# A change to a kernel

A Trainium2 kernel in raw Bass for eight cores. Each change is traced through the code before it is run; then its result is given, and at the end why.

## The inputs

From the reference program:

~~~python
kernel_name = 'mk_xattn_seq_d4_seqx_r4_e0c585'
~~~

The reference program's inputs, by name, type and shape, before any split over the cores:

~~~text
x: float32 [8, 256, 256]
ctx_1024: float32 [8, 256, 256]
mask_Bx1x1xS2_if1: int32 [8, 1, 1, 256]
mask_Bx1xSxS2_if1: int32 [8, 1, 256, 256]
L0_xattn_sa_wq: float32 [256, 256]
L0_xattn_sa_bq: float32 [256]
L0_xattn_sa_wk: float32 [256, 256]
L0_xattn_sa_bk: float32 [256]
L0_xattn_sa_wv: float32 [256, 256]
L0_xattn_sa_bv: float32 [256]
L0_xattn_sa_wo: float32 [256, 256]
L0_xattn_sa_bo: float32 [256]
L0_xattn_ca_wq: float32 [256, 256]
L0_xattn_ca_bq: float32 [256]
L0_xattn_ca_wk: float32 [256, 256]
L0_xattn_ca_bk: float32 [256]
L0_xattn_ca_wv: float32 [256, 256]
L0_xattn_ca_bv: float32 [256]
L0_xattn_ca_wo: float32 [256, 256]
L0_xattn_ca_bo: float32 [256]
L0_xattn_ffn_w1: float32 [1024, 256]
L0_xattn_ffn_b1: float32 [1024]
L0_xattn_ffn_w2: float32 [256, 1024]
L0_xattn_ffn_b2: float32 [256]
L0_xattn_ln1_g: float32 [256]
L0_xattn_ln1_b: float32 [256]
L0_xattn_ln2_g: float32 [256]
L0_xattn_ln2_b: float32 [256]
L0_xattn_ln3_g: float32 [256]
L0_xattn_ln3_b: float32 [256]
L1_xattn_e_wq: float32 [256, 256]
L1_xattn_e_wk: float32 [256, 256]
L1_xattn_e_wv: float32 [256, 256]
L1_xattn_e_wm: float32 [256, 256]
L1_xattn_e_w1: float32 [256, 512]
L1_xattn_e_w2: float32 [512, 256]
L1_xattn_e_g1: float32 [256]
L1_xattn_e_b1: float32 [256]
L1_xattn_e_g2: float32 [256]
L1_xattn_e_b2: float32 [256]
L1_xattn_d_wq0: float32 [256, 256]
L1_xattn_d_wk0: float32 [256, 256]
L1_xattn_d_wv0: float32 [256, 256]
L1_xattn_d_wm0: float32 [256, 256]
L1_xattn_d_wq1: float32 [256, 256]
L1_xattn_d_wk1: float32 [256, 256]
L1_xattn_d_wv1: float32 [256, 256]
L1_xattn_d_wm1: float32 [256, 256]
L1_xattn_d_w1: float32 [256, 512]
L1_xattn_d_w2: float32 [512, 256]
L1_xattn_d_g0: float32 [256]
L1_xattn_d_b0: float32 [256]
L1_xattn_d_g1: float32 [256]
L1_xattn_d_b1: float32 [256]
L1_xattn_d_g2: float32 [256]
L1_xattn_d_b2: float32 [256]
L2_xattn_sa_ln_g: float32 [256]
L2_xattn_sa_ln_b: float32 [256]
L2_xattn_sa_in_w: float32 [768, 256]
L2_xattn_sa_in_b: float32 [768]
L2_xattn_sa_out_w: float32 [256, 256]
L2_xattn_sa_out_b: float32 [256]
L2_xattn_ca_q_ln_g: float32 [256]
L2_xattn_ca_q_ln_b: float32 [256]
L2_xattn_ca_kv_ln_g: float32 [256]
L2_xattn_ca_kv_ln_b: float32 [256]
L2_xattn_ca_in_w: float32 [768, 256]
L2_xattn_ca_in_b: float32 [768]
L2_xattn_ca_out_w: float32 [256, 256]
L2_xattn_ca_out_b: float32 [256]
L2_xattn_moe_ln_g: float32 [256]
L2_xattn_moe_ln_b: float32 [256]
L2_xattn_router_w: float32 [8, 256]
L2_xattn_router_b: float32 [8]
L2_xattn_e_fc1_w: float32 [8, 1024, 256]
L2_xattn_e_fc1_b: float32 [8, 1024]
L2_xattn_e_fc2_w: float32 [8, 256, 1024]
L2_xattn_e_fc2_b: float32 [8, 256]
L3_xattn_mmha_wq: float32 [256, 256]
L3_xattn_mmha_wq_b: float32 [256]
L3_xattn_mmha_wk: float32 [256, 256]
L3_xattn_mmha_wk_b: float32 [256]
L3_xattn_mmha_wv: float32 [256, 256]
L3_xattn_mmha_wv_b: float32 [256]
L3_xattn_mmha_wo: float32 [256, 256]
L3_xattn_mmha_wo_b: float32 [256]
L3_xattn_mha_wq: float32 [256, 256]
L3_xattn_mha_wq_b: float32 [256]
L3_xattn_mha_wk: float32 [256, 256]
L3_xattn_mha_wk_b: float32 [256]
L3_xattn_mha_wv: float32 [256, 256]
L3_xattn_mha_wv_b: float32 [256]
L3_xattn_mha_wo: float32 [256, 256]
L3_xattn_mha_wo_b: float32 [256]
L3_xattn_ln1_g: float32 [256]
L3_xattn_ln1_b: float32 [256]
L3_xattn_ln2_g: float32 [256]
L3_xattn_ln2_b: float32 [256]
L3_xattn_ln3_g: float32 [256]
L3_xattn_ln3_b: float32 [256]
L3_xattn_ffn_w1: float32 [256, 1024]
L3_xattn_ffn_b1: float32 [1024]
L3_xattn_ffn_w2: float32 [1024, 256]
L3_xattn_ffn_b2: float32 [256]
~~~

## The kernel

This version passes the check below. Parts that the changes do not touch are left out, as marked.

~~~python
from contextlib import ExitStack
import numpy as np
import concourse.bass as bass
from concourse import mybir
F32 = mybir.dt.float32
F32R = mybir.dt.float32r
BF16 = mybir.dt.bfloat16
I32 = mybir.dt.int32
U32 = mybir.dt.uint32
ALU = mybir.AluOpType
ACT = mybir.ActivationFunctionType
AX = mybir.AxisListType
P = 128
B = 8
S = 256
D = 256
NT = S // P
NF = D // P
H = 16
DH = D // H
G = P // (2 * DH)
NE = 8
FE = 1024
EPS = 1e-5
SCALE = DH ** -0.5
# ... lines 26 to 36 left out
UNITS = ["L0s", "L0c", "L0f1", "L0f2", "L1e", "L1ef", "L1s", "L1c", "L1df", "L2s", "L2c"] + \
# ... lines 38 to 67 left out
for _n, _k in [(n, NF) for n in COLS] + [("L0_xattn_ffn_b1", 8), ("L3_xattn_ffn_b1", 8),
                                         ("experts", NE * FE // P), ("router_w", NF * NE), ("router_b", NE),
                                         ("iota", NE), ("key_ones", 1), ("query_ones", 1), ("even", 1), ("odd", 1), ("heads", 2 * 2 * G), ("ident", P),
                                         ("blocks", LB)]:
    COFF[_n] = _o
# ... lines 73 to 90 stand in the diff
    "L1df": dict(front=12, turned=3),
    "L3f": dict(front=14, turned=4),
    "start": 10,
    "Experts": dict(front=18, turned=4, logits=6),
# ... lines 95 to 99 left out
        self.sem, self.base = sem, base
    def at(self, k):
        return self.sem, self.base + k
class Core:
# ... lines 104 to 123 left out
        self.hi = [sb(f"w_hi{i}", [P, UNIT], F32R) for i in range(HI_SLOTS)]
        self.rows = [sb(f"rows{i}", [P, MAXROWS, D]) for i in range(ROW_SLOTS)]
        self.cols = sb("cols", [P, NCOLS])
        self.sel = sb("sel", [P, 4, G, P], F32R)
# ... lines 128 to 130 left out
        self.still = self.ident_bf[:, :].unsqueeze(1).broadcast_to([P, 2 * S // P, P])
        self.eps = sb("eps", [P, 1])
        self.exps, self.big = two_kinds("exps_sb", [P, 4 * UNIT])
        tile = lambda i: self.big[:, i * UNIT:(i + 1) * UNIT]
        self.qx = tile(0).rearrange("p (f g s) -> p f g s", f=NF, g=G)
        self.kx = [x.rearrange("p (f g s) -> p f g s", f=NF, g=G) for x in (tile(1), sb("kx_odd", [P, UNIT], F32R)[:, :])]
# ... lines 137 to 142 left out
        self.qh = sb("qh", [P, NF, S], F32R)
        self.ql = sb("ql", [P, NF, S], F32R)
        self.kh = sb("kh", [P, NF, S], F32R)
        self.kl = sb("kl", [P, NF, S], F32R)
        self.xh, self.xl = self.qh, self.ql
        self.vx = sb("vx", [P, NT, NF * G, 2, 2 * DH])
# ... lines 149 to 159 left out
        self.key_bias = sb("key_bias", [P, NT])
        self.key_row = sb("key_row", [1, S + P], F32R)
# ... lines 162 to 169 left out
        self.psum = ctx.enter_context(nc.psum_tensor("psum", [P, 8, 512], F32))
# ... lines 171 to 179 left out
    def keep_warm(self, pe, n, bank):
        for _ in range(n):
            pe.matmul(self.psum[:, bank, :], self.ident_bf[:, :], self.still,
                      start=True, stop=True)
# ... lines 184 to 188 left out
    def bank(self, i, a=2):
        return self.psum[:, i, :].rearrange("p (a n) -> p a n", a=a)
# ... lines 191 to 195 left out
    def unit(self, name):
        return self.ring[UINDEX[name] % RING]
    def unit_ready(self, name):
        i = UINDEX[name]
        return self.unit_in[i % RING].sem, 16 * (i // RING + 1)
# ... lines 201 to 205 left out
class Turn:
    BANKS = 0, 2
    def __init__(self, c, src, ready, out, ln=None, by_tile=True, takes=1):
        self.c, self.src, self.ready, self.out, self.ln = c, src, ready, out, ln
        self.behind = [NT - 1 - t if by_tile else 0 for t in range(NT)]
        self.turned = c.mark("turned", NF)
        self.taken_a = c.mark("turn_taken_act", takes)
        self.taken_v = c.mark("turn_taken_dve", takes)
    def tensor(self, pe):
        c = self.c
        ready, last = self.ready
        pe.wait_ge(*self.taken_a.at(0))
        pe.wait_ge(*self.taken_v.at(0))
        for t in range(NT):
            pe.wait_ge(ready, last - self.behind[t])
            for f in range(NF):
                m = pe.transpose(c.psum[:, self.BANKS[f], t * P:(t + 1) * P], self.src[:, t, f * P:(f + 1) * P], c.ident)
                if t == NT - 1:
                    m.then_inc(self.turned.sem, 1)
# ... lines 225 to 240 left out
    def done(self, eng):
        eng.wait_ge(*self.taken_a.at(1))
        eng.wait_ge(*self.taken_v.at(1))
class SplitTurn(Turn):
    def __init__(self, c, src, ready, ln=None):
        super().__init__(c, src, ready, c.xT, ln, takes=1 if ln else 0)
        self.hi_a, self.hi_v = c.mark("turn_hi_act", 1 if ln else NF), c.mark("turn_hi_dve", 1 if ln else 0)
        self.lo = c.mark("turn_lo", NF)
    def scalar(self, a):
# ... lines 250 to 256 left out
        for f in range(NF):
            a.wait_ge(*self.turned.at(f + 1))
            a.activation(c.xh[:, f, :], c.half(self.BANKS[f]), ACT.Copy).then_inc(self.hi_a.sem, 1)
    def vector(self, v):
        c = self.c
        if self.ln:
            v.wait_ge(*self.turned.at(NF))
# ... lines 264 to 266 left out
        for f in range(NF):
# ... lines 268 to 271 left out
            v.tensor_tensor(c.xl[:, f, :], self.out[:, f, :] if self.ln else c.half(self.BANKS[f]),
                            c.xh[:, f, :].bitcast(F32), ALU.subtract).then_inc(self.lo.sem, 1)
# ... lines 274 to 276 left out
    def done(self, pe):
        pe.wait_ge(*self.lo.at(NF))
class Rstd:
# ... lines 280 to 285 left out
    def stats_of(self, v, t, src):
        v.bn_stats(self.c.stats[:, t, :], src).then_inc(self.stats.sem, 1)
# ... lines 288 to 291 left out
    def scalar(self, a):
        c = self.c
        a.wait_ge(*self.mv.at(NT))
        a.activation(c.lnv[:, :], c.mv[:, :, 1], ACT.Ln, bias=c.eps[:, 0:1]).then_inc(self.lnv.sem, 1)
        a.wait_ge(*self.lnv.at(1))
        a.activation(c.rstd[:, :], c.lnv[:, :], ACT.Exp, scale=-0.5).then_inc(self.rstd.sem, 1)
class Norm:
    def __init__(self, c, src, ready):
        self.c, self.src, self.from_ = c, src, ready
# ... lines 301 to 319 left out
class Finish:
    def __init__(self, c, kind, layer, state, state_ready, bias, g):
        self.c, self.kind, self.layer, self.state, self.from_, self.bias, self.g = c, kind, layer, state, state_ready, bias, g
# ... lines 323 to 339 left out
    def vector(self, v):
# ... lines 341 to 348 left out
        src = out
        if self.kind == "post":
            src = [c.y[:, t, :] for t in range(NT)]
        for t in range(NT):
            v.wait_ge(*self.out_psum.at(t + 1))
            if self.kind == "post":
                v.tensor_tensor(src[t], out[t], c.xb[:, t, :], ALU.add).then_inc(self.yd.sem, 1)
# ... lines 356 to 364 left out
        for t in range(NT):
            last = c.row(self.layer, self.g + 1) if self.kind == "post" else c.xb[:, t, :]
# ... lines 367 to 376 left out
def project_tokens(c, pe, out, w, off, xT):
    for t in range(NT):
        for k in range(NF):
            a = off + k * D
            m = pe.matmul(out[:, t, :], xT[:, k, t * P:(t + 1) * P], w[:, a:a + D], start=k == 0, stop=k == NF - 1)
# ... lines 382 to 388 stand in the diff
    HALVES = 2
    UNITS = HALVES * NT
# ... lines 391 to 396 stand in the diff
        self.kvT, self.kv_ready = kvT if self.cross else c.xT, kv_ready
        n = self.BLOCKS
        mk = c.mark
        self.q_psum, self.k_psum, self.v_psum = mk("q_psum", NF), mk("k_psum", NF), mk("v_psum", 1)
        self.q_hi, self.q_lo, self.k_hi, self.k_lo = mk("q_hi", NF), mk("q_lo", NF), mk("k_hi", NF), mk("k_lo", NF)
# ... lines 402 to 408 stand in the diff
        self.neg_hi, self.neg_lo = mk("neg_hi", n), mk("neg_lo", n)
        self.neg_rows, self.guards = mk("neg_rows", n), mk("guards", n)
        self.keyed, self.exps = mk("keyed_scores", self.UNITS * n), mk("exps", self.UNITS * n)
        self.pv, self.weighted, self.sums_psum = mk("pv", n), mk("weighted", 1), mk("sums_psum", NF)
# ... lines 413 to 420 left out
        self.fill = None
        self.start = None
        self.next = None
        self.ahead = []
        self.zeros = None
        self.masks = {"self": (c.mask_q, c.mask_k), "causal": (c.causal_q, c.causal_k)}.get(mask)
    def queries_of(self, k):
        return slice(k * P if self.mask == "causal" else 0, S)
    def step(self, engine):
        if self.fill:
            next(self.fill[engine])
    def k_proj(self, pe, f):
        project_features(self.c, pe, self.c.half(self.K_BANK[f]), self.c.unit(self.name), NF * D, D, f, self.kvT
                         ).then_inc(self.k_psum.sem, 1)
# ... lines 435 to 474 stand in the diff
        if mask is not None:
            part = mask[:, tile, :] if self.mask == "self" else mask[:, :]
            at = slice(0, S) if self.mask == "self" else slice(tile * P, (tile + 1) * P)
# ... lines 478 to 487 stand in the diff
        elif n == 0:
            pe.wait_ge(*self.q_lo.at(NF))
            if self.cross:
# ... lines 491 to 501 stand in the diff
        seen = slice(0, (t + 1) * P if self.mask == "causal" else S)
        self.scores_of(pe, out, lambda x: c.qx[:, f, 2 * j + x, t * P:(t + 1) * P], lambda x: c.kx[i][:, f, 2 * j + x, :], mask, t, seen
                       ).then_inc(self.scores.sem, 1)
    def guard_rows(self, pe, b):
        c = self.c
        r = self.guard_row(b)
        pe.wait_ge(*self.guards.at(b))
        pe.wait_ge(*self.neg_lo.at(b + 1))
        for g in range(G):
            for t in range(NT):
                m = pe.transpose(self.guard_psum(b)[:, g, t * P:(t + 1) * P], c.negb[b % 2][:, t, g, :], c.ident_bf[:, :],
                                 tile_position=(0, r))
        m.then_inc(self.neg_rows.sem, 1)
    def guard_row(self, b):
        return HALF * self.block(b)[1] + GUARD
# ... lines 517 to 544 stand in the diff
        for g in range(G):
            q = self.queries_of(k)
            m = pe.matmul(self.pv_psum(b, 2 * DH * g)[:, q], c.vx[:, k, f * G + g, i, :],
                          c.e[b % 2][:, k, g, q], start=k == 0, stop=k == NT - 1, tile_position=(0, 2 * DH * g),
                          skip_group_check=True)
        if k == NT - 1:
            m.then_inc(self.pv.sem, 1)
    def pv_psum(self, b, row=None):
        rows = slice(0, P) if row is None else slice(row, row + 2 * DH)
# ... lines 554 to 557 left out
    def sums(self, pe, f, i):
        c = self.c
        if f == 0 and i == 0:
            pe.wait_ge(*self.weighted_even.at(1))
            pe.wait_ge(*self.picked.at(1))
        elif f == 0:
            pe.wait_ge(*self.weighted_odd.at(1))
        elif i == 0:
            pe.wait_ge(*self.picked.at(2))
        else:
            pe.wait_ge(*self.weighted.at(1))
        a = COFF["heads"] + i * 2 * G
        for t in range(NT):
            m = pe.matmul(self.sums_at(f)[:, t, i::2], c.pv_sb[:, f, i, t * P:(t + 1) * P], c.cols[:, a + i:a + 2 * G:2],
                          start=True, stop=True)
        if i:
            m.then_inc(self.sums_psum.sem, 1)
    def product(self, pe, f):
# ... lines 576 to 578 left out
        for t in range(NT):
            a = 3 * NF * D + f * D
            m = pe.matmul(c.half(2 * t), c.on[:, f, t * P:(t + 1) * P], w[:, a:a + D], start=f == 0, stop=f == NF - 1,
                          skip_group_check=True)
# ... lines 583 to 586 left out
    def spread_reciprocals(self, pe, f):
        c = self.c
        pe.wait_ge(*self.rcp_spread.at(f + 1))
        for t in range(NT):
            m = pe.matmul(c.psum[:, self.PV_BANK + f, S + t * P:S + (t + 1) * P],
                          c.rcp[:, f, t * P:(t + 1) * P], c.ident, start=True, stop=True)
        m.then_inc(self.rcp_psum.sem, 1)
    def context_keys(self, pe, f):
# ... lines 595 to 611 stand in the diff
            self.q_proj(pe, f)
            if not self.cross:
                self.k_proj(pe, f)
        if self.start:
# ... lines 616 to 710 stand in the diff
        a.wait_ge(*self.k_psum.at(f + 1))
        a.activation(c.kh[:, f, :], c.half(self.K_BANK[f]), ACT.Identity, bias=c.col(self.bk, f)).then_inc(self.k_hi.sem, 1)
    def q_split(self, a, f):
        c = self.c
        a.wait_ge(*self.q_psum.at(f + 1))
        a.activation(c.qh[:, f, :], c.half(self.Q_BANK[f]), ACT.Identity, bias=c.col(self.bq, f)).then_inc(self.q_hi.sem, 1)
    def k_stacked(self, a, f, i):
        c = self.c
        n = self.mine(f, self.cross)
        a.wait_ge(*self.k_sel.at(2 * f + n // 2))
        h = self.half(i)
        a.activation(c.kx[i][h, f, 0:n, :], self.stack_psum(self.SEL_K[f][0], n)[h], ACT.Identity, bias=c.col("key_ones")[h]
                     ).then_inc(self.kx_a.sem, 1)
    def k_second(self, a):
        c = self.c
        h = self.half(1)
        a.wait_ge(*self.k_sel.at(2))
        a.activation(c.kx[1][h, 0, :, :], self.stack_psum(self.SEL_K[0][0], G)[h], ACT.Identity, bias=c.col("key_ones")[h]
                     ).then_inc(self.kx_a.sem, 1)
    def half(self, i):
        return slice(HALF * i, HALF * (i + 1))
    def q_stacked(self, a, f):
        c = self.c
        n = self.mine(f, False)
        a.wait_ge(*self.q_sel.at(2 * f + n // 2))
        if self.mask == "keys":
            i = a.activation(c.qx[:, f, 0:n, :], self.stack_psum(self.SEL_Q[f][0], n), ACT.Identity, bias=c.col("query_ones"))
        else:
            i = a.activation(c.qx[:, f, 0:n, :], self.stack_psum(self.SEL_Q[f][0], n), ACT.Copy)
        i.then_inc(self.qx_a.sem, 1)
# ... lines 741 to 744 left out
    def scalar(self, a):
# ... lines 746 to 751 left out
        if self.cross:
            self.k_stacked(a, 0, 0)
        for f in range(NF):
            self.q_split(a, f)
            if not self.cross:
                self.k_split(a, f)
# ... lines 758 to 769 stand in the diff
            self.step("scalar")
# ... lines 771 to 787 stand in the diff
        self.fin.scalar(a)
    def take_guards(self, a, b):
        r = self.guard_row(b)
        a.wait_ge(*self.neg_rows.at(b + 1))
        a.activation(self.c.qx[r:r + 3, self.block(b)[0], :, :], self.guard_psum(b), ACT.Copy).then_inc(self.guards.sem, 1)
    def take_weighted(self, a):
        c = self.c
        a.wait_ge(*self.pv.at(self.BLOCKS))
        a.activation(c.pv_sb[:, 1, 1, :], self.pv_psum(self.BLOCKS - 1), ACT.Copy).then_inc(self.weighted.sem, 1)
    def k_rest(self, v, f):
        c = self.c
        v.wait_ge(*self.k_hi.at(f + 1))
        v.scalar_tensor_tensor(c.kl[:, f, :], c.half(self.K_BANK[f]), c.col(self.bk, f), c.kh[:, f, :].bitcast(F32),
                               ALU.add, ALU.subtract).then_inc(self.k_lo.sem, 1)
    def q_rest(self, v, f):
        c = self.c
# ... lines 804 to 819 stand in the diff
        v.wait_ge(*self.k_sel.at(2))
        v.tensor_scalar(c.kx[1][h, 0, :, :], self.stack_psum(self.SEL_K[0][0], G)[h], c.col("key_ones")[h], None, ALU.add
                        ).then_inc(self.kx_v.sem, 1)
    def stacked(self, v):
        c = self.c
        if not self.cross:
            h = self.half(0)
            v.wait_ge(*self.k_sel.at(2))
            v.tensor_scalar(c.kx[0][h, 0, 2:4, :], c.bank(self.SEL_K[0][1])[h], c.col("key_ones")[h], None, ALU.add
                            ).then_inc(self.kx_v.sem, 1)
        v.wait_ge(*self.q_sel.at(2))
# ... lines 831 to 834 left out
        i.then_inc(self.qx_v.sem, 1)
# ... lines 836 to 842 left out
    def take_odd(self, v):
        c = self.c
        v.wait_ge(*self.pv.at(self.BLOCKS - 1))
        v.tensor_copy(c.pv_sb[:, 0, 1, :], self.pv_psum(self.BLOCKS - 2)).then_inc(self.weighted_odd.sem, 1)
    def pick_odd(self, v, f):
        c = self.c
        if f:
            v.wait_ge(*self.weighted.at(1))
        else:
            v.wait_ge(*self.picked.at(1))
        src = c.pv_sb[:, f, 1, :] if f else self.pv_psum(self.BLOCKS - 2)
        v.scalar_tensor_tensor(c.picked[:, f, :], src, c.col("odd"), c.picked[:, f, :], ALU.mult, ALU.add
                               ).then_inc(self.picked.sem, 1)
    def reciprocals(self, v, f):
# ... lines 857 to 860 left out
        v.tensor_copy(c.rcp[:, f, :].rearrange("p (t h d) -> p t h d", t=NT, d=DH),
                      c.rcp_sums[:, f, :, :].unsqueeze(3).broadcast_to([P, NT, 2 * G, DH])).then_inc(self.rcp_spread.sem, 1)
# ... lines 863 to 867 left out
    def normalise(self, v):
        self.take_even(v)
        self.pick_even(v)
        self.take_odd(v)
# ... lines 872 to 896 stand in the diff
        for b in range(self.BLOCKS):
            neg, negb = c.neg[b % 2], c.negb[b % 2]
            for t in range(NT):
                for j in range(self.HALVES):
                    n = self.UNITS * b + self.HALVES * t + j
                    v.wait_ge(*self.scores.at(n + 1))
# ... lines 903 to 911 stand in the diff
            v.wait_ge(*self.neg_hi.at(b + 1))
            v.tensor_tensor(negb[:, :, :, 1], neg[:, :, :], negb[:, :, :, 0], ALU.subtract).then_inc(self.neg_lo.sem, 1)
            self.step("vector")
# ... lines 915 to 922 stand in the diff
        if self.start:
            self.start.double_context(pool)
        pool.wait_ge(*self.maxed.at(1))
        self.fin.gpsimd(pool)
        self.step("gpsimd")
        for layer, *which in self.ahead:
# ... lines 929 to 935 left out
class FeedForward:
    BANKS = (1, 3, 4, 5, 6, 7)
    def __init__(self, c, name, units, hi_slots, hidden, state, state_ready, b1, kind, bias, g, ln=None, full=None):
        self.full = c.hid if full is None else full
        self.hid_hi, self.hid_lo = c.tile(0), c.tile(3)
        self.banks = len(self.BANKS)
        self.place_left = None
        self.fill = None
        self.beside = None
        self.after = None
# ... lines 946 to 951 left out
        self.hi, self.lo = c.mark("hidden_hi", self.n), c.mark("hidden_lo", self.n)
# ... lines 953 to 960 left out
    def split_ahead(self, pool, m):
        c = self.c
        w = c.unit(self.units[m])
        hi, lo = self.weights(m)
        pool.wait_ge(*c.unit_ready(self.units[m]))
        if self.place_left:
            pool.wait_ge(*self.place_left[m])
        for x in range(PIECES):
            if x:
                pool.wait_ge(*self.w_lo.at(PIECES * m + x))
            pool.tensor_copy(hi[:, piece(x)], w[:, piece(x)]).then_inc(self.w_hi.sem, 1)
# ... lines 972 to 976 left out
    def tensor(self, pe):
# ... lines 978 to 986 left out
        for j in range(n):
            if j >= self.banks:
                pe.wait_ge(*self.taken(j - self.banks))
            out = c.half(self.BANKS[j % self.banks])
            columns = [slice(k * self.hidden + j * P, k * self.hidden + (j + 1) * P) for k in range(NF)]
# ... lines 992 to 1005 left out
        for j in range(n):
            if self.after and j == n - 1:
                self.after.turn_context(pe)
            pe.wait_ge(*self.lo.at(j + 1))
# ... lines 1010 to 1016 left out
    def scalar(self, a):
# ... lines 1018 to 1023 left out
        for j in range(self.n):
            a.wait_ge(*self.hid_psum.at(j + 1))
            bias = dict(bias=c.col(self.b1, j)) if self.b1 else {}
            src = c.half(self.BANKS[j % self.banks])
            a.activation(self.hid_hi[:, j, :], src, ACT.Relu, **bias).then_inc(self.hi.sem, 1)
            if j % 2 == 0:
                a.activation(self.full[:, j, :], src, ACT.Relu, **bias).then_inc(self.full_a.sem, 1)
# ... lines 1031 to 1035 left out
    def vector(self, v):
# ... lines 1037 to 1040 left out
        for j in range(self.n):
            if j % 2:
                v.wait_ge(*self.hi.at(j + 1))
                src = c.half(self.BANKS[j % self.banks])
# ... lines 1045 to 1061 left out
class LinearAttention:
# ... lines 1063 to 1066 left out
        self.next = None
        self.turn = Turn(c, state, state_ready, c.xT)
        self.cross = context is not None
# ... lines 1070 to 1077 left out
        self.v_psum, self.vo, self.kv_psum, self.bd = mk(kv + "v_psum", 1), mk(kv + "v", 1), mk(kv + "kv_psum", 1), mk(kv + "blocks", 1)
# ... lines 1079 to 1085 left out
        self.qT, self.kt, self.mT, self.vo_sb, self.bd_sb, self.kvT = c.rcp, c.on, c.y, c.vo, c.bd, c.xT
# ... lines 1087 to 1094 left out
    def v_proj(self, pe):
        project_tokens(self.c, pe, self.c.bank(self.V), self.c.unit(self.name), 2 * NF * D, self.kvT).then_inc(self.v_psum.sem, 1)
# ... lines 1097 to 1113 left out
    def tensor(self, pe):
# ... lines 1115 to 1149 left out
        for f in range(NF):
            pe.wait_ge(*(self.mt_a, self.mt_v)[f].at(1))
            for t in range(NT):
                a = 3 * NF * D + f * D
                m = pe.matmul(c.half(2 * t), self.mT[:, f, t * P:(t + 1) * P], w[:, a:a + D], start=f == 0, stop=f == NF - 1,
                              skip_group_check=True)
# ... lines 1156 to 1227 left out
class ContextNorm:
# ... lines 1229 to 1233 left out
        self.turned, self.taken = c.mark("normed_context_turned", 1), c.mark("normed_context_taken", NF)
# ... lines 1235 to 1242 left out
    def take(self, a):
        c = self.c
        a.wait_ge(*self.turned.at(1))
        for f in range(NF):
            a.activation(c.ctxnT[:, f, :], c.bank(self.BANK)[:, f, :], ACT.Identity, bias=c.col("L2_xattn_ca_kv_ln_b", f),
                         scale=c.col("L2_xattn_ca_kv_ln_g", f)).then_inc(self.taken.sem, 1)
# ... lines 1249 to 1257 left out
        self.psum, self.taken = mk("psum", self.STEPS), mk("taken", self.STEPS)
        self.exp, self.keys, self.queries = mk("exp", 2), mk("keys", 2), mk("queries", 2)
# ... lines 1260 to 1262 left out
        self.xb, self.scaled, self.done = mk("plus_bias", 2), mk("scaled", 2 * NT), mk("done", 2 * NT)
        self.ready = self.done.at(2 * NT)
        self.bank = c.bank(self.BANK)
        self.norm = None
        slot = [c.hid[:, 2 * i:2 * i + 2, :] for i in range(4)]
        self.exps, self.relus, self.kt, self.qT = slot
# ... lines 1269 to 1393 left out
        psum = self.bank.rearrange("p a n -> p (a n)")[:, 0:NF * LB].rearrange("p (f n) -> p f n", f=NF)
# ... lines 1395 to 1463 left out
class Experts:
    NB = FE // P // 2
    BANKS = (3, 4, 5, 1)
    LAST_OUT = 0, 2
    OUT = 6
    AHEAD = HI_SLOTS // 2
    def __init__(self, c, state_ready, ln):
# ... lines 1471 to 1475 left out
        self.lg_psum, self.step, self.top = mk("logits_psum", 1), mk("gate_step", 10), mk("gate_top", 2 * NT)
# ... lines 1477 to 1489 left out
        for e in range(NE):
            c.unit_done[f"E{e}1"], c.unit_done[f"E{e}2"] = self.hid_psum.at(self.NB * (e + 1)), self.out.at(e + 1)
            for m in range(2):
                ahead = e < self.AHEAD
                hi, lo = ("pool", "pool") if ahead else ("act", ("dve", "pool")[m])
# ... lines 1495 to 1497 left out
    def unit(self, e, m):
        c = self.c
        i = UINDEX[f"E{e}{m + 1}"] % RING
        return c.ring[i], c.ring_lo[i], c.hi[(2 * e + m) % HI_SLOTS]
# ... lines 1502 to 1505 left out
    def make_hi(self, eng, copy, e, m):
        c = self.c
        who, n, _, _ = self.plan[e, m]
        w, lo, hi = self.unit(e, m)
# ... lines 1510 to 1512 left out
    def make_lo(self, eng, e, m, at=slice(0, UNIT)):
        who_hi, n_hi, who, n = self.plan[e, m]
        w, lo, hi = self.unit(e, m)
# ... lines 1516 to 1518 left out
    def split_ahead(self, pool, e, m):
        who_hi, n_hi, who_lo, n_lo = self.plan[e, m]
        w, lo, hi = self.unit(e, m)
# ... lines 1522 to 1596 left out
    def scalar(self, a):
# ... lines 1598 to 1605 left out
        for e in range(NE):
            for j in range(self.NB):
# ... lines 1608 to 1610 left out
                for f in (2 * j, 2 * j + 1):
                    a.activation(c.hid[:, f, :], c.bank(self.BANKS[j])[:, f % 2, :], ACT.Gelu,
                                 bias=c.col("experts", e * FE // P + f)).then_inc(self.gelu.sem, 1)
# ... lines 1614 to 1661 left out
        def step(ins):
            n[0] += 1
            ins.then_inc(self.step.sem, 1)
            v.wait_ge(*self.step.at(n[0]))
# ... lines 1666 to 1747 left out
                         d["rows"][ROFF[name]:ROFF[name] + n, :].partition_broadcast(P)).then_inc(sem, 16)
# ... lines 1749 to 1762 left out
                a.dma_start(kr, d["key_row"]).then_inc(mask_in.sem, 16)
# ... lines 1764 to 1768 left out
            def tensor(self, pe):
                pe.wait_ge(*set_up.at(1))
                for _ in range(WARM["start"]):
                    pe.matmul(c.psum[:, 7, :], c.mask_q[:, 0, 0:P], c.mask_k[:, :, :].rearrange("p t s -> p (t s)"), start=True, stop=True)
                pe.wait_ge(*cols_in.at(16))
                pe.wait_ge(*set_up.at(3))
# ... lines 1775 to 1825 left out
        l0s = add(Attention(c, "L0s", x_in.at(16), "L0_xattn_sa_bq", "L0_xattn_sa_bk", "post", 2, mask="self", by_tile=False))
# ... lines 1827 to 1829 left out
        l0s.next, l0s.start = l0c, start
# ... lines 1831 to 1835 left out
        fill = dict.fromkeys(("tensor", "scalar", "vector", "gpsimd"))
        l0s.fill_left, l0c.fill_left = context.taken.at(7), context.taken.at(context.STEPS - 1)
        l0s.values_bank = context.taken.at(2)
        l0s.fill = l0c.fill = l0f.fill = fill
# ... lines 1840 to 1844 left out
        l1s.next = l0f.after = l1c
# ... lines 1846 to 1850 left out
        l2s.next = l2c
# ... lines 1852 to 1856 left out
        l3s.next = l3c
# ... lines 1858 to 1861 left out
        l0s.ahead = [(l0f, 0), (l0f, 1)]
        l2s.ahead = [(moe, 0, 0), (moe, 0, 1)]
        l2c.ahead = [(moe, 1, 0), (moe, 1, 1)]
        l3s.ahead = [(l3f, 0), (l3f, 1)]
# ... lines 1866 to 1973 left out
        mask, keys = a["mask_Bx1xSxS2_if1"][b, 0], a["mask_Bx1x1xS2_if1"][b, 0, 0]
# ... lines 1975 to 1986 left out
~~~

## The check

Each version is built for the chip and then run in the instruction-level simulator with its race detector on. The run must end, and the outputs must be finite and agree with the reference within bounds. A version can fail by a data race, a semaphore race, a deadlock, NaN or inf, wrong values, a read of memory that it has not written, or a refusal by the build. The simulator fills memory that was never written with NaN and refuses most reads of bytes that still belong to an earlier tile. The race detector takes semaphore waits and drains, with what follows from them, as order. Queue order serves between TensorE's matmuls and transposes, except in the row-tile case below; on another engine it does not order a compute instruction's write after an earlier compute instruction's read, whatever the distance. It also counts as data races, when nothing orders them, two engines on one PSUM bank and 32-partition quadrant, reads included; two matmuls from different row tiles of one tiling mode into one bank and quadrant; and two Pool instructions in which different Q7 cores both read or both write the same 16 partitions, the cores being counted from each operand's start partition. A wait on an engine's compute instruction covers its earlier compute instructions. Most reads of SBUF or PSUM bytes last written under another tensor's name are refused, padding included.

## Change 1, to the kernel above

~~~diff
--- before.py
+++ after.py
@@ -73,18 +73,12 @@
     _o += _k
 NCOLS = _o
 WARM = {
-    "L0s": dict(front=0, turned=14, split=1, evac=2, guards=4, rows2=1, rows3=0, loop_start=0, columns=0, loop=0, weighted=2,
-                sums=3, spread=3, product=3),
-    "L0c": dict(front=8, turned=3, split=2, evac=1, guards=4, rows2=2, rows3=0, loop_start=0, columns=0, loop=0, weighted=2,
-                sums=3, spread=4, product=3),
-    "L2s": dict(front=24, turned=3, split=1, evac=1, guards=2, rows2=1, rows3=1, loop_start=0, columns=0, loop=1, weighted=2,
-                sums=3, spread=3, product=3),
-    "L2c": dict(front=4, turned=3, split=2, evac=1, guards=3, rows2=1, rows3=1, loop_start=0, columns=0, loop=1, weighted=2,
-                sums=3, spread=4, product=3),
-    "L3s": dict(front=14, turned=3, split=1, evac=1, guards=2, rows2=1, rows3=1, loop_start=0, columns=0, loop=1, weighted=2,
-                sums=3, spread=3, product=3),
-    "L3c": dict(front=4, turned=3, split=2, evac=1, guards=3, rows2=1, rows3=1, loop_start=0, columns=0, loop=1, weighted=2,
-                sums=3, spread=4, product=3),
+    "L0s": dict(front=0, turned=14, rows=3, columns=0, weighted=1, spread=2),
+    "L0c": dict(front=6, turned=0, rows=2, columns=2, weighted=2, spread=2),
+    "L2s": dict(front=20, turned=3, rows=3, columns=0, weighted=1, spread=2),
+    "L2c": dict(front=1, turned=0, rows=2, columns=2, weighted=2, spread=2),
+    "L3s": dict(front=12, turned=3, rows=3, columns=0, weighted=1, spread=2),
+    "L3c": dict(front=1, turned=0, rows=2, columns=2, weighted=2, spread=2),
     "L0f": dict(front=14, turned=3),
     "L1s": dict(front=3, turned=2, queries=2, message=6, product=1),
     "L1c": dict(front=11, turned=3, queries=6, message=6, product=1),
@@ -382,7 +376,6 @@
     return m
 class Attention:
     Q_BANK, K_BANK = (3, 0), (4, 5)
-    SEL_K, SEL_Q = ((6, 7), (4, 5)), ((2, 3), (6, 7))
     ROW_BANKS, GUARD_BANK, COLUMN_BANK, PV_BANK = (0, 1, 2), 3, 4, 6
     LAST_BANK = 1
     BLOCKS = 2 * NF
@@ -391,6 +384,8 @@
     def __init__(self, c, name, state_ready, bq, bk, kind, g, mask=None, ln=None, kvT=None, kv_ready=None, by_tile=True):
         self.c, self.name, self.bq, self.bk, self.mask = c, name, bq, bk, mask
         self.cross = kvT is not None
+        self.SEL_K = (6, 7), ((4, 5) if self.cross else (6, 7))
+        self.SEL_Q = (2, 3), ((6, 7) if self.cross else (4, 5))
         self.V_BANK = 1 if self.cross else self.PV_BANK + 1
         self.norm = Norm(c, c.X, state_ready) if ln else None
         self.turn = Turn(c, c.xn if ln else c.X, self.norm.ready if ln else state_ready, c.xT, ln, by_tile)
@@ -402,7 +397,7 @@
         self.q_sel, self.k_sel = mk("q_stacked", NF * G // 2), mk("k_stacked", NF * G // 2)
         self.qx_a, self.qx_v = mk("qx_act", NF), mk("qx_dve", 1)
         self.kx_a, self.kx_v = mk("kx_act", 3 if self.cross else 4), mk("kx_dve", 1)
-        self.kx_at = {(0, 0): (1, 0), (0, 1): (1, 1), (1, 0): (2, 1), (1, 1): (3, 1)} if self.cross else \
+        self.kx_at = {(0, 0): (1, 0), (0, 1): (0, 1), (1, 0): (2, 1), (1, 1): (3, 1)} if self.cross else \
                      {(0, 0): (1, 1), (0, 1): (2, 1), (1, 0): (3, 1), (1, 1): (4, 1)}
         self.vx = mk("values", 2)
         self.scores, self.maxed = mk("scores", self.UNITS * n), mk("maxed", self.UNITS * n)
@@ -435,40 +430,71 @@
     def q_proj(self, pe, f):
         project_features(self.c, pe, self.c.half(self.Q_BANK[f]), self.c.unit(self.name), 0, D, f, self.c.xT
                          ).then_inc(self.q_psum.sem, 1)
-    def v_proj(self, pe):
-        project_tokens(self.c, pe, self.c.bank(self.V_BANK), self.c.unit(self.name), 2 * NF * D, self.kvT
-                       ).then_inc(self.v_psum.sem, 1)
+    def v_proj(self, pe, t):
+        c = self.c
+        w, out = c.unit(self.name), c.bank(self.V_BANK)
+        for k in range(NF):
+            a = 2 * NF * D + k * D
+            m = pe.matmul(out[:, t, :], self.kvT[:, k, t * P:(t + 1) * P], w[:, a:a + D], start=k == 0, stop=k == NF - 1)
+        if t == NT - 1:
+            m.then_inc(self.v_psum.sem, 1)
+    def own_values(self, pe, t):
+        self.keys_there(pe, 1, 1)
+        pe.wait_ge(*self.c.unit_ready(self.name))
+        if self.fill:
+            pe.wait_ge(*self.values_bank)
+        self.v_proj(pe, t)
     def block(self, b):
         return b % NF, b // NF
     def keys_there(self, pe, f, i):
         a, v = self.kx_at[f, i]
         pe.wait_ge(*self.kx_a.at(a))
         pe.wait_ge(*self.kx_v.at(v))
-    def stack(self, pe, banks, which, hi, lo, f, lo_ready, done, early, mask=None):
-        c = self.c
-        out = lambda g: c.psum[:, banks[g // 2], (g % 2) * S:(g % 2 + 1) * S]
-        def high(g):
-            pe.matmul(out(g), c.sel[:, which, g, :], hi[:, f, :], start=g % 2 == 0, stop=False, skip_group_check=True)
-        for g in range(early):
-            high(g)
-        pe.wait_ge(*lo_ready)
-        for bank in range(G // 2):
-            here = range(2 * bank, 2 * bank + 2)
-            for g in here:
-                if g >= early:
-                    high(g)
-            for g in here:
-                m = pe.matmul(out(g), c.sel[:, which + 1, g, :], lo[:, f, :], start=False, stop=mask is None, skip_group_check=True)
-                if mask is not None:
-                    m = pe.matmul(out(g), mask[:, S:S + P], mask[:, 0:S], start=False, stop=True, skip_group_check=True)
-            m.then_inc(done.sem, 1)
+    def stack_psum_of(self, banks, g):
+        return self.c.psum[:, banks[g // 2], (g % 2) * S:(g % 2 + 1) * S]
+    def stack_high(self, pe, banks, which, hi, f, gs):
+        for g in gs:
+            pe.matmul(self.stack_psum_of(banks, g), self.c.sel[:, which, g, :], hi[:, f, :], start=g % 2 == 0, stop=False, skip_group_check=True)
+    def stack_low(self, pe, banks, which, lo, f, gs, done, mask=None):
+        for g in gs:
+            out = self.stack_psum_of(banks, g)
+            m = pe.matmul(out, self.c.sel[:, which + 1, g, :], lo[:, f, :], start=False, stop=mask is None, skip_group_check=True)
+            if mask is not None:
+                m = pe.matmul(out, mask[:, S:S + P], mask[:, 0:S], start=False, stop=True, skip_group_check=True)
+            if g % 2:
+                m.then_inc(done.sem, 1)
     def stack_k(self, pe, f):
-        pe.wait_ge(*self.k_hi.at(NF if f else 1))
-        mask = self.c.key_row[0:1, :] if self.mask == "keys" else None
-        self.stack(pe, self.SEL_K[f], 2, self.c.kh, self.c.kl, f, self.k_lo.at(NF if f else 1), self.k_sel, 0 if f else G, mask)
-    def stack_q(self, pe, f):
-        pe.wait_ge(*self.q_hi.at(f + 1))
-        self.stack(pe, self.SEL_Q[f], 0, self.c.qh, self.c.ql, f, self.q_lo.at(f + 1), self.q_sel, G if f else G // 2)
+        c = self.c
+        mask = c.key_row[0:1, :] if self.mask == "keys" else None
+        pe.wait_ge(*self.k_hi.at(f + 1))
+        if f and self.cross:
+            pe.wait_ge(*self.k_lo.at(NF))
+        elif f:
+            self.keys_there(pe, 0, 0)
+            self.keys_there(pe, 0, 1)
+        self.stack_high(pe, self.SEL_K[f], 2, c.kh, f, range(G))
+        pe.wait_ge(*self.k_lo.at(f + 1))
+        self.stack_low(pe, self.SEL_K[f], 2, c.kl, f, range(G), self.k_sel, mask)
+    def first_queries(self, pe):
+        c = self.c
+        first, rest = range(G // 2), range(G // 2, G)
+        pe.wait_ge(*self.q_hi.at(1))
+        self.stack_high(pe, self.SEL_Q[0], 0, c.qh, 0, first)
+        pe.wait_ge(*self.q_lo.at(1))
+        self.stack_low(pe, self.SEL_Q[0], 0, c.ql, 0, first, self.q_sel)
+        self.stack_high(pe, self.SEL_Q[0], 0, c.qh, 0, rest)
+        self.stack_low(pe, self.SEL_Q[0], 0, c.ql, 0, rest, self.q_sel)
+    def second_queries_high(self, pe):
+        if self.cross:
+            self.keys_there(pe, 0, 0)
+            self.keys_there(pe, 0, 1)
+        else:
+            pe.wait_ge(*self.k_lo.at(NF))
+        pe.wait_ge(*self.q_hi.at(NF))
+        self.stack_high(pe, self.SEL_Q[1], 0, self.c.qh, 1, range(G))
+    def second_queries_low(self, pe):
+        pe.wait_ge(*self.q_lo.at(NF))
+        self.stack_low(pe, self.SEL_Q[1], 0, self.c.ql, 1, range(G), self.q_sel)
     def scores_of(self, pe, out, lhs, rhs, mask, tile, seen):
         for x in range(2):
             m = pe.matmul(out[:, x, seen], lhs(x), rhs(x)[:, seen], start=x == 0, stop=mask is None, skip_group_check=True)
@@ -478,10 +504,12 @@
             m = pe.matmul(out[:, :, at], self.c.ident_bf[:, :], part.unsqueeze(1).broadcast_to([P, 2, at.stop - at.start]),
                           start=False, stop=True, skip_group_check=True)
         return m
-    def score_rows(self, pe, b, t, j):
-        c = self.c
+    def place_of(self, n):
+        return (n // self.UNITS, *divmod(n % self.UNITS, self.HALVES))
+    def score_rows(self, pe, n):
+        c = self.c
+        b, t, j = self.place_of(n)
         f, i = self.block(b)
-        n = self.UNITS * b + self.HALVES * t + j
         rows = len(self.ROW_BANKS)
         if n >= rows:
             pe.wait_ge(*self.maxed.at(n - rows + 1))
@@ -491,11 +519,17 @@
                 pe.wait_ge(*self.vx.at(2))
             if self.zeros:
                 pe.wait_ge(*self.zeros)
-        if t == 0 and j == 0:
+        if n == 0:
+            pe.wait_ge(*self.qx_a.at(1))
+            pe.wait_ge(*self.kx_a.at(1))
+        elif n == 1:
+            pe.wait_ge(*self.qx_v.at(1))
+            self.keys_there(pe, 0, 0)
+        elif t == 0 and j == 0:
             if i == 0:
                 pe.wait_ge(*self.qx_a.at(f + 1))
-                if f == 0:
-                    pe.wait_ge(*self.qx_v.at(1))
+            else:
+                pe.wait_ge(*self.guards.at(f + 1))
             self.keys_there(pe, f, i)
         out = c.bank(self.ROW_BANKS[n % rows])
         mask = self.masks[0] if self.masks else None
@@ -517,28 +551,31 @@
     def guard_psum(self, b):
         r = self.guard_row(b)
         return self.c.psum[r:r + 3, self.GUARD_BANK, :].bitcast(BF16).rearrange("p (g s) -> p g s", s=S)
-    def score_columns(self, pe, b, k):
-        c = self.c
+    def score_columns(self, pe, x):
+        c = self.c
+        b, k, j = self.place_of(x)
         f, i = self.block(b)
         mask = self.masks[1] if self.masks else None
-        if k == 0:
+        if k == 0 and j == 0:
             pe.wait_ge(*self.guards.at(b + 1))
-        for j in range(self.HALVES):
-            x = self.UNITS * b + self.HALVES * k + j
-            if x < self.HALVES:
+        if x < self.HALVES:
+            if self.cross:
                 self.keys_there(pe, 1, 1)
             else:
-                pe.wait_ge(*self.exps.at(x - 1))
-            c.keep_warm(pe, WARM[self.name]["columns"], self.COLUMN_BANK + j)
-            self.scores_of(pe, c.bank(self.COLUMN_BANK + j), lambda x: c.kx[i][:, f, 2 * j + x, k * P:(k + 1) * P],
-                           lambda x: c.qx[:, f, 2 * j + x, :], mask, k, self.queries_of(k)).then_inc(self.keyed.sem, 1)
+                pe.wait_ge(*self.qx_a.at(NF))
+        else:
+            pe.wait_ge(*self.exps.at(x - 1))
+        self.scores_of(pe, c.bank(self.COLUMN_BANK + j), lambda x: c.kx[i][:, f, 2 * j + x, k * P:(k + 1) * P],
+                       lambda x: c.qx[:, f, 2 * j + x, :], mask, k, self.queries_of(k)).then_inc(self.keyed.sem, 1)
     def values(self, pe, b, k):
         c = self.c
         f, i = self.block(b)
         if b == 0 and k == 0:
-            pe.wait_ge(*self.qx_a.at(NF))
-        if b == 0 and not self.cross:
-            pe.wait_ge(*self.vx.at(2))
+            if self.cross:
+                pe.wait_ge(*self.qx_a.at(NF))
+            else:
+                self.keys_there(pe, 1, 1)
+                pe.wait_ge(*self.vx.at(2))
         if self.fill and b == self.BLOCKS // 2 and k == 0:
             pe.wait_ge(*self.fill_left)
         pe.wait_ge(*self.exps.at(self.UNITS * b + 2 * (k + 1)))
@@ -595,17 +632,19 @@
         pe.wait_ge(*self.c.unit_ready(self.name))
         pe.wait_ge(*self.kv_ready)
         self.k_proj(pe, f)
-    def tensor(self, pe):
-        c = self.c
+    def front(self, pe):
+        c = self.c
+        warm = WARM[self.name]
         if self.cross:
             self.context_keys(pe, 1)
-            self.v_proj(pe)
+            for t in range(NT):
+                self.v_proj(pe, t)
             self.stack_k(pe, 0)
-        c.keep_warm(pe, WARM[self.name]["front"], self.GUARD_BANK)
+        c.keep_warm(pe, warm["front"], self.GUARD_BANK)
         self.turn.tensor(pe)
         if self.cross:
             self.stack_k(pe, 1)
-        c.keep_warm(pe, WARM[self.name]["turned"], self.GUARD_BANK)
+        c.keep_warm(pe, warm["turned"], self.GUARD_BANK)
         pe.wait_ge(*(self.start.first_ready if self.start else c.unit_ready(self.name)))
         self.turn.done(pe)
         for f in range(NF):
@@ -616,95 +655,143 @@
             self.start.turn_context(pe)
             for mark in self.start.selected:
                 pe.wait_ge(*mark)
-        c.keep_warm(pe, WARM[self.name]["split"], 2)
         if not self.cross:
             self.stack_k(pe, 0)
-        self.stack_q(pe, 0)
-        if self.cross:
-            self.keys_there(pe, 0, 1)
-            self.stack_q(pe, 1)
-            pe.wait_ge(*self.vx.at(2))
-        else:
-            self.stack_k(pe, 1)
-        pe.wait_ge(*self.q_lo.at(NF))
-        c.keep_warm(pe, WARM[self.name]["evac"], 0)
+        self.first_queries(pe)
+        self.second_queries_high(pe)
         if self.start:
             for mark in self.start.ready:
                 pe.wait_ge(*mark)
-        for n in range(len(self.ROW_BANKS)):
-            self.score_rows(pe, 0, *divmod(n, self.HALVES))
+        self.score_rows(pe, 0)
+        self.second_queries_low(pe)
+        self.score_rows(pe, 1)
+        self.score_rows(pe, 2)
         if not self.cross:
-            self.keys_there(pe, 0, 1)
-            self.stack_q(pe, 1)
-        self.score_rows(pe, 0, 1, 1)
-        self.score_rows(pe, 1, 0, 0)
+            self.stack_k(pe, 1)
+        self.score_rows(pe, 3)
+        c.keep_warm(pe, warm["rows"], self.GUARD_BANK)
+        self.score_rows(pe, 4)
+        self.score_rows(pe, 5)
+    def middle_self(self, pe):
+        self.guard_rows(pe, 0)
+        self.score_rows(pe, 6)
+        self.score_rows(pe, 7)
+        if self.fill:
+            self.keys_there(pe, 1, 1)
+            self.step("tensor")
+            self.step("tensor")
+        else:
+            self.own_values(pe, 0)
+        self.score_rows(pe, 8)
+        self.score_columns(pe, 0)
+        self.score_rows(pe, 9)
+        self.score_columns(pe, 1)
+        if self.fill:
+            self.own_values(pe, 0)
+        self.own_values(pe, 1)
+        self.score_columns(pe, 2)
+        self.score_rows(pe, 10)
+        self.guard_rows(pe, 1)
+        self.score_rows(pe, 11)
+        self.score_columns(pe, 3)
+        if self.fill:
+            pe.wait_ge(*self.vx.at(2))
+            self.step("tensor")
+        self.score_rows(pe, 12)
+        self.score_rows(pe, 13)
+        self.score_columns(pe, 4)
+        self.score_columns(pe, 5)
+        self.guard_rows(pe, 2)
+        self.score_rows(pe, 14)
+        self.step("tensor")
+        self.score_columns(pe, 6)
+        self.score_rows(pe, 15)
+        self.score_columns(pe, 7)
+        self.values(pe, 0, 0)
+        self.values(pe, 0, 1)
+        self.values(pe, 1, 0)
+        self.step("tensor")
+        self.score_columns(pe, 8)
+        self.score_columns(pe, 9)
+        self.guard_rows(pe, 3)
+        self.step("tensor")
+        self.values(pe, 1, 1)
+        self.score_columns(pe, 10)
+        self.values(pe, 2, 0)
+        self.score_columns(pe, 11)
+        self.step("tensor")
+    def middle_cross(self, pe):
+        self.score_rows(pe, 6)
+        self.guard_rows(pe, 0)
+        self.score_rows(pe, 7)
         self.keys_there(pe, 1, 1)
-        c.keep_warm(pe, WARM[self.name]["guards"], 5)
-        self.guard_rows(pe, 0)
-        self.score_rows(pe, 1, 0, 1)
-        c.keep_warm(pe, WARM[self.name]["rows2"], 5)
-        self.score_rows(pe, 1, 1, 0)
-        pe.wait_ge(*self.qx_a.at(NF))
         if self.fill:
+            pe.wait_ge(*self.qx_a.at(NF))
             self.step("tensor")
-        c.keep_warm(pe, WARM[self.name]["rows3"], 5)
-        self.score_rows(pe, 1, 1, 1)
-        if self.fill:
             self.step("tensor")
-        c.keep_warm(pe, WARM[self.name]["loop_start"], 5)
-        for b in range(self.BLOCKS - 1):
-            ahead = b + 2 < self.BLOCKS
-            self.score_columns(pe, b, 0)
-            if ahead:
-                self.score_rows(pe, b + 2, 0, 0)
-            if b == 0 and not self.cross:
-                pe.wait_ge(*c.unit_ready(self.name))
-                if self.fill:
-                    pe.wait_ge(*self.values_bank)
-                self.v_proj(pe)
-            else:
-                if self.fill:
-                    self.step("tensor")
-                else:
-                    if b == 1 and not self.cross:
-                        pe.wait_ge(*self.vx.at(2))
-                    c.keep_warm(pe, WARM[self.name]["loop"], 7)
-            if b:
-                self.values(pe, b - 1, 0)
-            self.guard_rows(pe, b + 1)
-            self.score_columns(pe, b, 1)
-            if ahead:
-                self.score_rows(pe, b + 2, 0, 1)
-                self.score_rows(pe, b + 2, 1, 0)
-            if b:
-                self.values(pe, b - 1, 1)
-            if ahead:
-                self.score_rows(pe, b + 2, 1, 1)
-            if self.fill:
-                if b == 0 and not self.cross:
-                    pe.wait_ge(*self.vx.at(2))
-                self.step("tensor")
-        last = self.BLOCKS - 1
-        self.score_columns(pe, last, 0)
-        self.values(pe, last - 1, 0)
-        self.values(pe, last - 1, 1)
-        self.score_columns(pe, last, 1)
+        else:
+            self.c.keep_warm(pe, WARM[self.name]["columns"], 5)
+        self.score_columns(pe, 0)
+        self.score_rows(pe, 8)
+        self.score_rows(pe, 9)
+        self.score_columns(pe, 1)
+        self.step("tensor")
+        self.score_rows(pe, 10)
+        self.score_columns(pe, 2)
+        self.guard_rows(pe, 1)
+        self.score_columns(pe, 3)
+        self.score_rows(pe, 11)
+        self.step("tensor")
+        self.values(pe, 0, 0)
+        self.score_rows(pe, 12)
+        self.score_rows(pe, 13)
+        self.score_columns(pe, 4)
+        self.score_rows(pe, 14)
+        self.score_columns(pe, 5)
+        self.guard_rows(pe, 2)
+        self.score_rows(pe, 15)
+        self.step("tensor")
+        self.score_columns(pe, 6)
+        self.values(pe, 0, 1)
+        self.score_columns(pe, 7)
+        self.values(pe, 1, 0)
+        self.step("tensor")
+        self.score_columns(pe, 8)
+        self.score_columns(pe, 9)
+        self.guard_rows(pe, 3)
+        self.step("tensor")
+        self.score_columns(pe, 10)
+        self.values(pe, 1, 1)
+        self.values(pe, 2, 0)
+        self.score_columns(pe, 11)
+        self.step("tensor")
+    def tensor(self, pe):
+        c = self.c
+        warm = WARM[self.name]
+        self.front(pe)
+        if self.cross:
+            self.middle_cross(pe)
+        else:
+            self.middle_self(pe)
+        self.score_columns(pe, 12)
+        self.score_columns(pe, 13)
+        self.values(pe, 2, 1)
+        self.score_columns(pe, 14)
         self.sums(pe, 0, 0)
+        self.score_columns(pe, 15)
         self.sums(pe, 0, 1)
-        self.values(pe, last, 0)
-        c.keep_warm(pe, WARM[self.name]["weighted"], self.GUARD_BANK)
+        self.values(pe, 3, 0)
+        self.values(pe, 3, 1)
+        self.spread_reciprocals(pe, 0)
         self.sums(pe, 1, 0)
-        self.spread_reciprocals(pe, 0)
-        self.values(pe, last, 1)
+        c.keep_warm(pe, warm["weighted"], 5)
+        self.sums(pe, 1, 1)
         self.product(pe, 0)
-        c.keep_warm(pe, WARM[self.name]["sums"], 5)
-        self.sums(pe, 1, 1)
+        self.spread_reciprocals(pe, 1)
         if self.next:
             self.next.context_keys(pe, 0)
         else:
-            c.keep_warm(pe, WARM[self.name]["spread"], 5)
-        self.spread_reciprocals(pe, 1)
-        c.keep_warm(pe, WARM[self.name]["product"], 1)
+            c.keep_warm(pe, warm["spread"], 5)
         self.product(pe, 1)
     def k_split(self, a, f):
         c = self.c
@@ -758,12 +845,15 @@
         if not self.cross:
             self.k_stacked(a, 0, 0)
         self.q_stacked(a, 0)
-        if not self.cross:
-            self.k_second(a)
         if self.start:
             self.start.take_context(a)
-        self.k_stacked(a, 1, 0)
-        self.q_stacked(a, 1)
+        if self.cross:
+            self.k_stacked(a, 1, 0)
+            self.q_stacked(a, 1)
+        else:
+            self.k_second(a)
+            self.q_stacked(a, 1)
+            self.k_stacked(a, 1, 0)
         self.k_stacked(a, 1, 1)
         self.take_guards(a, 0)
         for _ in range(2):
@@ -771,17 +861,19 @@
         for b in range(self.BLOCKS):
             if b >= 2:
                 a.wait_ge(*self.pv.at(b - 1))
-            for k in range(NT):
-                for j in range(self.HALVES):
-                    a.wait_ge(*self.keyed.at(self.UNITS * b + self.HALVES * k + j + 1))
-                    bias = dict(bias=c.key_bias[:, k:k + 1]) if self.mask == "keys" else {}
-                    q = self.queries_of(k)
-                    a.activation(c.e[b % 2][:, k, 2 * j:2 * j + 2, q], c.bank(self.COLUMN_BANK + j)[:, :, q], ACT.Exp, scale=SCALE, **bias
-                                 ).then_inc(self.exps.sem, 1)
-                if k == 0 and b + 1 < self.BLOCKS:
-                    self.take_guards(a, b + 1)
-                if b + 1 < self.BLOCKS and (b or k or self.cross):
-                    self.step("scalar")
+            for n in range(self.UNITS):
+                k, j = divmod(n, self.HALVES)
+                x = self.UNITS * b + n
+                a.wait_ge(*self.keyed.at(x + 1))
+                bias = dict(bias=c.key_bias[:, k:k + 1]) if self.mask == "keys" else {}
+                q = self.queries_of(k)
+                a.activation(c.e[b % 2][:, k, 2 * j:2 * j + 2, q], c.bank(self.COLUMN_BANK + j)[:, :, q], ACT.Exp, scale=SCALE, **bias
+                             ).then_inc(self.exps.sem, 1)
+                if b + 1 < self.BLOCKS:
+                    if n == (1 if b else 2):
+                        self.take_guards(a, b + 1)
+                    if j and (b or k or self.cross):
+                        self.step("scalar")
         self.take_weighted(a)
         if self.next:
             self.next.k_split(a, 0)
@@ -804,16 +896,15 @@
         v.wait_ge(*self.q_hi.at(f + 1))
         v.scalar_tensor_tensor(c.ql[:, f, :], c.half(self.Q_BANK[f]), c.col(self.bq, f), c.qh[:, f, :].bitcast(F32),
                                ALU.add, ALU.subtract).then_inc(self.q_lo.sem, 1)
-    def spread_values(self, v):
+    def spread_values(self, v, x):
         c = self.c
         v.wait_ge(*c.rows_ready(self.name))
         v.wait_ge(*self.v_psum.at(1))
         src = c.bank(self.V_BANK).rearrange("p t (u x d) -> p t u x d", x=2, d=DH)
         bv = c.row(self.name, 0).rearrange("p (u x d) -> p u x d", x=2, d=DH)
-        for x in range(2):
-            v.tensor_tensor(c.vx[:, :, :, x, x * DH:(x + 1) * DH], src[:, :, :, x, :],
-                            bv[:, :, x, :].unsqueeze(1).broadcast_to([P, NT, H // 2, DH]), ALU.add
-                            ).then_inc(self.vx.sem, 1)
+        v.tensor_tensor(c.vx[:, :, :, x, x * DH:(x + 1) * DH], src[:, :, :, x, :],
+                        bv[:, :, x, :].unsqueeze(1).broadcast_to([P, NT, H // 2, DH]), ALU.add
+                        ).then_inc(self.vx.sem, 1)
     def keys_second(self, v):
         c = self.c
         h = self.half(1)
@@ -872,25 +963,29 @@
         self.pick_odd(v, 0)
         self.reciprocals(v, 0)
         self.multiply(v, 0)
+        self.pick_odd(v, 1)
         self.reciprocals(v, 1)
-        self.pick_odd(v, 1)
         self.multiply(v, 1)
     def vector(self, v):
         c = self.c
         if self.norm:
             self.norm.find(v)
         if self.cross:
-            self.k_rest(v, 1)
+            self.k_rest(v, 0)
         if self.norm:
             self.norm.apply(v)
+        if self.cross:
+            self.k_rest(v, 1)
         self.turn.vector(v)
         if self.cross:
-            self.spread_values(v)
+            self.spread_values(v, 0)
             self.keys_second(v)
         for f in range(NF):
             self.q_rest(v, f)
             if not self.cross:
                 self.k_rest(v, f)
+            elif f == 0:
+                self.spread_values(v, 1)
         if self.start:
             self.start.set_masks(v)
         self.stacked(v)
@@ -903,9 +998,9 @@
                     keys = (t + 1) * P if self.mask == "causal" else S
                     v.tensor_reduce(neg[:, t, 2 * j:2 * j + 2], c.bank(self.ROW_BANKS[n % len(self.ROW_BANKS)])[:, :, 0:keys],
                                     AX.X, ALU.max, negate=True).then_inc(self.maxed.sem, 1)
-                if b == 2 and t == 0 and not self.cross:
-                    self.spread_values(v)
-                elif b >= 2 and t == 0:
+                    if b == 2 and n % self.UNITS in (1, 2) and not self.cross:
+                        self.spread_values(v, n % self.UNITS - 1)
+                if t == 0 and (b == 2 and self.cross or b == 3):
                     self.step("vector")
             v.wait_ge(*self.maxed.at(self.UNITS * (b + 1)))
             v.tensor_reduce(negb[:, :, :, 0], neg[:, :, :].unsqueeze(3), AX.X, ALU.max).then_inc(self.neg_hi.sem, 1)
@@ -915,8 +1010,6 @@
         for _ in range(2):
             self.step("vector")
         self.normalise(v)
-        if self.next:
-            self.next.k_rest(v, 0)
         self.fin.vector(v)
     def gpsimd(self, pool):
         c = self.c
~~~

### Trace

1. The diff, hunk by hunk.
 - `WARM`: new keys and counts for six attentions.
 - `SEL_K`/`SEL_Q` become per instance. Cross keeps K (6,7)/(4,5) and Q (2,3)/(6,7). Self gets K (6,7) twice and Q (2,3)/(4,5).
 - `kx_at[(0,1)]` for cross becomes (0,1).
 - `v_proj` is split by tile, and `own_values` is added.
 - `stack` is split into high and low parts.
 - `score_rows` and `score_columns` take a flat index, with changed waits.
 - `values`: the first waits change.
 - `tensor` is written out as `front`, `middle_self`/`middle_cross` and a tail.
 - `scalar`: stacking order changes, as does the place of `take_guards`.
 - `vector`: `spread_values` is split, `k_rest(0)` moves to the owner, and `pick_odd(1)` moves earlier.

2. Warm keys. The code uses `front`, `turned`, `rows`, `columns`, `weighted` and `spread`, and all six are in each entry. `rows` writes bank 3, whose stacked queries g=2,3 are read by `stacked`. `score_rows(1)` has waited `qx_v.at(1)` first, so that use is ordered.

3. Does the self second query stack overwrite live K projections in banks 4,5? `second_queries_high` waits `k_lo.at(NF)`. `k_rest` is their last reader and itself waits `k_hi`. For cross the target is (6,7), read by ACT for half 0 (`kx_a` 1) and by DVE for half 1 (`kx_v` 1). `keys_there(0,0)` and `keys_there(0,1)` give (1,0) and (0,1), which covers both readers.

4. Self `stack_k(1)` reuses (6,7). Its waits are (1,1) and (2,1). ACT now issues `k_stacked(0,0)`, `k_second`, `k_stacked(1,0)`, `k_stacked(1,1)`, numbered 1 to 4, so `kx_a` 2 is `k_second`. The DVE read of bank 7 is `kx_v` 1. All readers are covered.

5. First query stack. The first half (g 0,1) goes to bank 2. The rest goes to bank 3 after `q_lo.at(1)`, when the projection in bank 3 has been read. Increments fall at g=1 and g=3, so `q_sel` reaches 1, 2, then 3, 4. Within a bank the even g starts and the odd g finds its bits cleared, as the Trainium skill's PSUM page describes for disjoint columns.

6. Guard rows. `take_guards(0)` writes `qx` rows for f=0. Rows 8 to 11 read f=0 and now wait `guards.at(1)`; row 12 waits `guards.at(2)`. `take_guards(2)` comes after keyed 6, so columns 0 to 3 have finished with f=0. `take_guards(3)` comes after keyed 10, so columns 4 to 7 have finished with f=1. On ACT, `take_guards(1)` sits after x=2, and PE issues `guard_rows(1)` before column 3 in both middles. No cycle arises here.

7. Self values. DVE waits `v_psum` after maxed 10. PE issues `own_values(1)` after rows 9, before rows 10. `spread_values(1)` follows n=10, and rows 10 is issued before the `vx.at(2)` wait. This ordering can be satisfied.

8. Moved `k_rest(0)`. It now runs after the previous `fin.vector`, whose products PE has already issued. `stack_k(0)` waits `k_lo.at(1)`. Bank 4 is next written after `k_lo.at(NF)`.

9. Tail. `pick_odd(0)` reads its PSUM source before `spread_reciprocals(0)` can write, through `rcp_spread` 1. `pick_odd(1)` waits `weighted` 1, and the needed `values(3, 1)` is already issued. `picked[:, 1]` from `pick_even` is covered by the chain `rcp_spread` 1, then `rcp_psum`, then `multiply(0)`. The warm matmuls in bank 5 follow the wait for exps 16.

10. Fill steps, counted. In old self, PE had 2 before the loop, 1 in b=0, 2 in b=1 and 2 in b=2: 7. ACT made 2+1+2+2 = 7. Old cross had 8 on PE and 8 on ACT. New self on PE has 2, then one after column 3, one after rows 14, one after `values(1,0)`, one after `guard_rows(3)`, and one after column 11: 7. New cross has 8. The totals hold, so no generator is exhausted by this.

11. Are the positions right against `fill_left`? `l0s.fill_left, l0c.fill_left = context.taken.at(7), context.taken.at(context.STEPS - 1)`, and `values` has `if self.fill and b == self.BLOCKS // 2 and k == 0: pe.wait_ge(*self.fill_left)`. So `values(pe, 2, 0)` in L0s waits for taken 7. Formerly that call stood after the loop, behind all 7 tensor steps. Now `middle_self` ends:
 - `guard_rows(3)`, then step 6;
 - `values(1,1)`, column 10;
 - `values(2,0)`, column 11;
 - step 7.
 PE therefore waits for taken 7 having run six steps.

12. Does a step make one take? The generator bodies are left out. The constants fit one each: `values_bank` is taken 2 and is waited after two steps; L0s left at 7 after seven. `self.psum, self.taken = mk("psum", self.STEPS), mk("taken", self.STEPS)` pair them. If psum 7 is made by tensor step 7, PE can never reach it, since its queue is in order. ACT's step 7 also sits after `keyed.at(12)`, which is column 11, itself behind the blocked `values(2,0)`. The ACT side of the cycle closes too if ACT does the taking.

13. Could taken 7 come from six steps? Two steps must give exactly the two takes before `v_proj` uses bank 7. Seven takes by step six would need an uneven step and an empty seventh, which nothing printed suggests. If step 7 did write the context bank, it would land after block 2 had begun there. L0c has the same shape: `values(2,0)` follows 7 of its 8 steps, 14 in all, and waits for `STEPS - 1`, previously met after 15.

14. One more place: in `middle_self` rows 7 (waits maxed 5) now precedes tensor step 1, while DVE makes its first step after block 0, before maxed 5. Formerly step 1 came after rows 6, which needs maxed 4. If DVE's first step needs psum 1, this is an earlier cycle of the same kind. The body is unseen, so it stays possible.

15. Weighing. Bank and guard accesses close on printed waits. The misplaced `values(2,0)` against taken 7 in L0s is independent of schedule, given one take per step, and blocks PE for ever. The forecast is a deadlock in the first attention, with a small chance that unseen generator bodies avoid it.

Verdict before the run: it deadlocks (chance of passing: 10 in 100).

### Result

The version deadlocked.

~~~text
DeadlockException: Deadlock detected!
simulate(): machine quiescent with 15 timeline(s) still parked — deadlock:
  Core 0: PE waits for ACT, ACT waits for PE.
  Core 0: PE is stuck at I-480 (EventSemaphore, just before kernel.py:584): context_taken (Sem172) is 6 and must be >= 7. ACT I-3717 (Activation, kernel.py:1438) would add 1, but comes 20 instructions after I-3678, where ACT is stuck; 6 more instructions
~~~

## Trying a fix

Step 12 found it: PE holds `values(2, 0)` at context_taken 6 of 7; ACT's Activation at line 1438 stands behind its stuck I-3678, likely `keyed.at(12)`. The message is cut. Both middles must issue column 11 and the last step first if ACT does the taking; ACT then needs both, so moving the step alone would fail.

~~~diff
--- before.py
+++ after.py
@@ -718,7 +718,7 @@
         self.values(pe, 1, 1)
         self.score_columns(pe, 10)
-        self.values(pe, 2, 0)
         self.score_columns(pe, 11)
         self.step("tensor")
+        self.values(pe, 2, 0)
     def middle_cross(self, pe):
         self.score_rows(pe, 6)
@@ -763,7 +763,7 @@
         self.score_columns(pe, 10)
         self.values(pe, 1, 1)
-        self.values(pe, 2, 0)
         self.score_columns(pe, 11)
         self.step("tensor")
+        self.values(pe, 2, 0)
     def tensor(self, pe):
         c = self.c
~~~

Column 11 lets ACT reach its seventh step in L0s, and PE has issued the matching tensor step before it waits. All 15 rows-and-step calls keep their count, and `exps.at(10)` still precedes block 2's values. L0c gets the same order. The main risk is a second fault that the stall hid: L0c now has `score_rows(pe, 7)` before its first step, and its left-out generator body may need the old order. The tail's new order also has not run yet. Chance of passing: 77 in 100.

The patched version passed the check.

The run confirms that the stall is gone and that no later fault shows; the patched version was not run on a chip. The patch cures the fault and gives up only issuing block 2's first values ahead of column 11 and of the last tensor step, in the four attentions without `fill` too, which never had this wait. The L0c hunk was not tested alone, so of "Both middles must" only the stall in L0s is shown, and there the patch moved column 11 and the last step together: `STEPS` is not printed, and if it is 15, L0c waits for take 14, which the 14 steps before its `values(2, 0)` could have met. "15 rows-and-step calls" is false: 15 counts the `self.step("tensor")` calls alone, 7 and 8.

## Why change 1 failed

The rule comes from the code and the message: a queue cannot pass its own unmet wait, so everything that the awaited take needs from PE, directly or through the waits that stand before that take in the queue of the engine that makes it, must be issued before PE's wait. By the TensorE page only LDWEIGHTS moves ahead there, and ScalarE and VectorE are strict FIFO, so a chip would hang too. Before the change PE had issued every column of block 2 and all the tensor steps by the end of the loop, and `values` of block 2 came after it.

The trace in hindsight. The forecast was right. Steps 11 and 12 decided it, from the step count in step 10: 7 in L0s and 8 in L0c, which recount correctly.

Steps 12 and 13 guessed one take per step because the generator bodies are left out. The value 6, where PE had issued six tensor steps, agrees with this.

Step 14 left open an earlier cycle through rows 7 ahead of the first tensor step. The failing run got past that place in L0s, and the patched version keeps that order in both middles and passes, so the doubt is settled. Step 13's L0c case was never reached in the failing run; the patched version moves that call too, so whether it would have stalled alone was not run.

To carry over. When an interleaved issue order is rewritten by hand, count for each wait on a side task's semaphore how many of that task's steps every engine involved can have made by then, leaving out the steps gated by instructions that now stand behind the wait.
